# A change to a kernel

A Trainium2 kernel in raw Bass. Each change is traced through the code before it is run; then its result is given, and at the end why.

## The inputs

From the reference program:

~~~python
kernel_name = 'mk_decoder_postln_d1_seqx_r8_80f83f'
~~~

The reference program's inputs, by name, type and shape:

~~~text
x: float32 [16, 128, 128]
ctx_1024: float32 [16, 128, 128]
L0_attn_w_qkv: float32 [6, 128, 384]
L0_attn_w_out: float32 [6, 128, 128]
L0_attn_b_out: float32 [6, 128]
L0_attn_gamma: float32 [6, 128]
L0_attn_beta: float32 [6, 128]
L0_xattn_sa_wq: float32 [128, 128]
L0_xattn_sa_bq: float32 [128]
L0_xattn_sa_wk: float32 [128, 128]
L0_xattn_sa_bk: float32 [128]
L0_xattn_sa_wv: float32 [128, 128]
L0_xattn_sa_bv: float32 [128]
L0_xattn_sa_wo: float32 [128, 128]
L0_xattn_sa_bo: float32 [128]
L0_xattn_sa_g: float32 [128]
L0_xattn_sa_bt: float32 [128]
L0_xattn_ca_wq: float32 [128, 128]
L0_xattn_ca_bq: float32 [128]
L0_xattn_ca_wk: float32 [128, 128]
L0_xattn_ca_bk: float32 [128]
L0_xattn_ca_wv: float32 [128, 128]
L0_xattn_ca_bv: float32 [128]
L0_xattn_ca_wo: float32 [128, 128]
L0_xattn_ca_bo: float32 [128]
L0_xattn_ca_g: float32 [128]
L0_xattn_ca_bt: float32 [128]
L0_xattn_f_w1: float32 [128, 512]
L0_xattn_f_b1: float32 [512]
L0_xattn_f_w2: float32 [512, 128]
L0_xattn_f_b2: float32 [128]
L0_xattn_f_g: float32 [128]
L0_xattn_f_bt: float32 [128]
L0_ffn_router_w: float32 [8, 128]
L0_ffn_router_b: float32 [8]
L0_ffn_w1: float32 [8, 128, 512]
L0_ffn_b1: float32 [8, 512]
L0_ffn_w2: float32 [8, 512, 128]
L0_ffn_b2: float32 [8, 128]
L0_ffn_gamma: float32 [128]
L0_ffn_beta: float32 [128]
~~~

## The kernel

This version passes the check below. Parts that the changes do not touch are left out, as marked.

~~~python
from contextlib import ExitStack
import numpy as np
import concourse.bass as bass
from concourse import mybir
F32 = mybir.dt.float32
BF16 = mybir.dt.bfloat16
ALU = mybir.AluOpType
ACT = mybir.ActivationFunctionType
AX = mybir.AxisListType
P = 128
B = 16
DEPTH = 6
GB = 4
G = B // GB
W = GB * P
ITEMS = DEPTH * G
EPS = 1e-5
H = 16
DH = P // H
SIDES, TILES = 2, H // 2
PAIRS = 6
ROWS = PAIRS * DH
Q_PARTS = (0, 0, 0, 1, 1, 2)
K_PARTS = (0, 1, 2, 0, 1, 0)
OP = SIDES * ROWS
MAX_ROWS = slice(OP, OP + 3)
UNITS = 4
UT = TILES // UNITS
HALF = 2 * GB
ALL = 2 * B
VW = 32
MASKED = -3.0e38
SCALE = float(1.0 / np.sqrt(np.float32(DH)))
FC = 4
FFN_ITEMS = 2 * G
R_SA_BV, R_SA_BO, R_SA_G, R_SA_BT, R_CA_BV, R_CA_BO, R_CA_G, R_CA_BT = range(DEPTH, DEPTH + 8)
R_B2, R_G, R_BT = DEPTH + 8, DEPTH + 9, DEPTH + 10
NROWS = DEPTH + 14
C_BQ, C_BK, C_B1 = 2 * DEPTH, 2 * DEPTH + 1, 2 * DEPTH + 4
NCOLS = 2 * DEPTH + 4 + 2 * FC
class Names:
    pass
class Item:
    def __init__(self, n, layer, g):
        self.n, self.layer, self.g = n, layer, g
def at_least(eng, sem, count):
    if isinstance(count, int) and count <= 0:
        return
    eng.wait_ge(sem, count)
def wait_apart(eng, s, *waits):
    waits = [(sem, count if isinstance(count, int) else eng.snap(eng.to_reg(count))) for sem, count in waits]
    eng.wait_ge(s.ident_set, 2)
    for sem, count in waits:
        at_least(eng, sem, count)
def per_batch(ap):
    return ap.rearrange("p (b t) -> p b t", t=P)
def spread(ap, n):
    return ap.unsqueeze(2).to_broadcast([ap.shape[0], ap.shape[1], n])
def each_batch(ap, n=GB):
    return ap.unsqueeze(1).to_broadcast([ap.shape[0], n, ap.shape[1]])
def columns(b):
    return slice(b * P, b * P + P)
def group(g):
    return bass.ds(g * W, W)
def allocate(nc, ctx):
    def sb(name, shape, dt=F32):
        return ctx.enter_context(nc.sbuf_tensor(name, shape, dt))
# ... lines 68 to 76 left out
    m.row = sb("row", [P, NROWS, P])
    m.col = sb("col", [P, NCOLS])
    m.bq = sb("bq", [P, 2])
    m.ident = sb("ident", [P, P])
# ... lines 81 to 97 left out
    m.xT = sb("xT", [P, G, W])
# ... lines 99 to 101 left out
    m.v_self = sb("v_self", [P, B, P])
    m.v_cross = sb("v_cross", [P, B, P])
    m.v_pad = sb("v_pad", [P, 2, H, VW])
# ... lines 105 to 108 left out
    m.o_T = sb("o_T", [P, W])
# ... lines 110 to 122 left out
    at = 2 * (q_size + k_size)
    m.q_parts = half[:, at:at + parts_size].rearrange("p (a t) -> p a t", a=3)
    m.kp_self = half[:, at + parts_size:at + 2 * parts_size].rearrange("p (a t) -> p a t", a=3)
    at = at // 2 + parts_size
    m.prob = arena[:, at:at + UNITS * W].rearrange("p (u t) -> p u t", u=UNITS)
    m.hidden = arena[:, 0:2 * FC * W].rearrange("p (r c t) -> p r c t", r=2, c=FC)
    m.bank = [ctx.enter_context(nc.psum_tensor(f"bank{n}", [P, W], F32))[:, :] for n in range(8)]
    return m
def semaphores(nc, ctx):
    s = Names()
    def new(name):
        return ctx.enter_context(nc.semaphore(name))
# ... lines 135 to 148 left out
    s.ident_bf_set = new("ident_bf_set")
    s.half_set = new("half_set")
    s.mask_set = new("mask_set")
    s.v_pad_set = new("v_pad_set")
    s.zero_set = new("zero_set")
    s.ones_set = new("ones_set")
    s.ring_set = new("ring_set")
    s.bq_set = new("bq_set")
    s.bn_done = new("bn_done")
    s.mv_done = new("mv_done")
    s.veps_done = new("veps_done")
    s.rstd_done = new("rstd_done")
    s.nmean_done = new("nmean_done")
# ... lines 162 to 192 left out
    s.y_ready = new("y_ready")
    s.t_done = new("t_done")
    s.xT_ready = new("xT_ready")
    s.proj_done = new("proj_done")
    s.full_ready = new("full_ready")
# ... lines 198 to 201 left out
    s.v_ready = new("v_ready")
    s.v_pad_ready = new("v_pad_ready")
# ... lines 204 to 210 left out
    s.negmax_T_ready = new("negmax_T_ready")
    s.ST_done = new("ST_done")
    s.exp_done = new("exp_done")
    s.prob_masked = new("prob_masked")
    s.PV_done = new("PV_done")
    s.o_T_ready = new("o_T_ready")
    s.AT_done = new("AT_done")
    s.o_recip_ready = new("o_recip_ready")
    s.o_ready = new("o_ready")
# ... lines 220 to 226 left out
    s.a_nmean = new("a_nmean")
    s.a_rstd = new("a_rstd")
    s.a_nmr = new("a_nmr")
    s.a_norm = new("a_norm")
    s.a_scaled = new("a_scaled")
    s.a_shifted = new("a_shifted")
    s.y_next = new("y_next")
    s.f_base_ready = new("f_base_ready")
    s.f_D_done = new("f_D_done")
    s.f_relu = new("f_relu")
    s.f_H_done = new("f_H_done")
    s.f_sum = new("f_sum")
    s.f_bn1 = new("f_bn1")
# ... lines 240 to 255 left out
def stage(i, c, back):
    n = G * i + (c - back)
    if isinstance(n, int) and not 0 <= n < ITEMS:
        return None
    return Item(n=n, layer=i + (c - back) // G, g=(c - back) % G)
def slots(eng, slot):
    for c in range(2 + G):
        slot(0, c)
    with eng.Fori(1, DEPTH - 1) as i:
        for c in range(2, 2 + G):
            slot(i, c)
    for c in range(2, 2 + G):
        slot(DEPTH - 1, c)
T_CTX, T_X1, T_X2, T_FFN = 0, 4, 8, 12
M_CTX, M_SELF, M_CROSS = 0, 4, 12
V_CTX, V_SELF = 0, 4
PROJ = (2, 4)
SPILLS = 2 * SIDES * 3 * 16
LOADS = 3 * 16
def sync_program(sp, m, s, a):
    tokens = lambda dram, g: dram[GB * g:GB * g + GB].rearrange("b n d -> n b d")
    sp.dma_start(per_batch(m.xr[:, group(0)]), tokens(a.x, 0)).then_inc(s.x_in[0], 16)
    sp.dma_start(per_batch(m.y[:, group(0)]), tokens(a.context, 0)).then_inc(s.ctx_in[0], 16)
    sp.dma_start(m.col[:, :], a.cols).then_inc(s.cols_in, 16)
    sp.dma_start(m.w_att[:, :, :], a.w_att.rearrange("l d c -> d l c")).then_inc(s.w_att_in, 16)
    sp.dma_start(m.row[:, :, :], a.rows.rearrange("r (a d) -> a r d", a=1).to_broadcast([P, NROWS, P])).then_inc(s.rows_in, 16)
    for g in range(1, G):
        sp.dma_start(per_batch(m.y[:, group(g)]), tokens(a.context, g)).then_inc(s.ctx_in[g], 16)
        sp.dma_start(per_batch(m.xr[:, group(g)]), tokens(a.x, g)).then_inc(s.x_in[g], 16)
        if g == 1:
            sp.dma_start(m.w_qkv[:, :, :], a.w_qkv.rearrange("l d c -> d l c")).then_inc(s.w_qkv_in, 16)
    sp.dma_start(m.w_out[:, :, :], a.w_out.rearrange("l d c -> d l c")).then_inc(s.w_out_in, 16)
    sp.dma_start(m.x0[:, :].rearrange("p (b d) -> p b d", d=P), a.x.rearrange("b n d -> n b d")).then_inc(s.x_again, 16)
    sp.dma_start(m.w1[:, :, :], a.w1.rearrange("f d c -> d f c")).then_inc(s.w_ffn_in, 16)
    sp.dma_start(m.w2[:, :, :, :], a.w2.rearrange("f (c h) e -> h f c e", c=FC)).then_inc(s.w_ffn_in, 16)
    def spill(j, scratch, parts, order):
        for side in range(SIDES):
# ... lines 293 to 304 left out
    def load(j):
        ring = j % 2
        sp.wait_ge(s.spilled[j], SPILLS)
        for side in range(SIDES):
            sp.dma_start(m.q_op[ring][side * ROWS:side * ROWS + ROWS, :, side, :],
                         a.q_rows[j, side].rearrange("a (f i) t -> (a f) i t", i=TILES)).then_inc(s.op_loaded[ring], 16)
        sp.dma_start(m.k_op[ring][0:OP, :, :], a.k_rows[j].rearrange("s a (f i) t -> (s a f) i t", i=TILES))\
          .then_inc(s.op_loaded[ring], 16)
# ... lines 313 to 338 left out
def gpsimd_program(pool, m, s):
# ... lines 340 to 350 left out
    def norm(it):
# ... lines 352 to 354 left out
        pool.tensor_scalar(m.veps[:, g, :], m.mv[:, g, :, 1], EPS, None, ALU.add).then_inc(s.veps_done, 1)
        pool.tensor_scalar(m.nmean[:, g, :], m.mv[:, g, :, 0], -1.0, None, ALU.mult).then_inc(s.nmean_done, 1)
        pool.wait_ge(s.veps_done, n + 1)
        pool.tensor_tensor(m.rstd[:, g, :], m.veps[:, g, :], m.minus_half[:, :], ALU.pow).then_inc(s.rstd_done, 1)
# ... lines 359 to 365 left out
        xg = per_batch(m.xr[:, group(g)])
        pool.tensor_tensor(xg, xg, each_batch(m.row[:, it.layer, :]), ALU.add).then_inc(s.bias_added, 1)
    norm(stage(0, 0, 0))
    norm(stage(0, 1, 0))
    def slot(i, c):
# ... lines 371 to 380 left out
        if c == 1:
            pool.memset(m.v_pad[:, :, :, :], 0.0).then_inc(s.v_pad_set, 1)
            pool.wait_ge(s.v_pad_set, 1)
            pool.memset(m.v_pad[:, :, :, DH:DH + 1], 1.0).then_inc(s.v_pad_set, 1)
        if c == 2:
            pool.memset(m.q_zero, 0.0).then_inc(s.zero_set, 1)
        if c == 3:
            pool.wait_ge(s.bias_added, coming.n + 1)
            pool.memset(m.k_op[0][MAX_ROWS, :, :], 1.0).then_inc(s.ones_set, 1)
            pool.wait_ge(s.ones_set, 1)
    slots(pool, slot)
    for g in range(G):
        pool.wait_ge(s.b1_mv, GB * g + GB)
        if g == 0:
            pool.wait_ge(s.xn_ready, ITEMS)
        pool.tensor_scalar(m.veps[:, g, :], m.mv[:, g, :, 1], EPS, None, ALU.add).then_inc(s.b1_veps, 1)
        pool.tensor_scalar(m.nmean[:, g, :], m.mv[:, g, :, 0], -1.0, None, ALU.mult).then_inc(s.b1_nmean, 1)
        pool.wait_ge(s.b1_veps, g + 1)
        pool.tensor_tensor(m.rstd[:, g, :], m.veps[:, g, :], m.minus_half[:, :], ALU.pow).then_inc(s.b1_rstd, 1)
# ... lines 400 to 405 left out
    for g in range(G):
        pool.wait_ge(s.x1_ready, g + 1)
        pool.tensor_tensor(per_batch(m.y[:, group(g)]), per_batch(m.x0[:, group(g)]), each_batch(m.row[:, R_SA_BO, :]),
                           ALU.add).then_inc(s.y_ready, 1)
    pool.wait_ge(s.v_pad_set, 2)
    for n in range(ALL + 6):
        k = n - 2
        if 0 <= k < ALL:
            pool.wait_ge(s.v_ready, V_SELF + G if k < B else V_CTX + G)
            at_least(pool, s.PV_done, UNITS * (k - 1))
            v = (m.v_self, m.v_cross)[k // B]
            pool.tensor_copy(m.v_pad[:, k % 2, :, 0:DH], v[:, k % B, :].rearrange("p (h d) -> p h d", d=DH))\
                .then_inc(s.v_pad_ready, 1)
        for u in range(UNITS):
            if 0 <= k < B:
                pool.wait_ge(s.exp_done, UNITS * k + u + 1)
                prob = m.prob[:, u, :].rearrange("p (h t) -> p h t", t=P)
                pool.affine_select(out=prob, in_=prob, compare_op=ALU.is_ge, fill=0.0, base=0,
                                   pattern=[[0, GB], [1, P]], channel_multiplier=-1).then_inc(s.prob_masked, 1)
            gg = (n - 8) // GB
            if u == 3 and n % GB == 0 and 0 <= gg < 2 * G:
                g = gg % G
                pool.wait_ge(s.a_mv, GB * gg + GB)
                pool.tensor_scalar(m.veps[:, g, :], m.mv[:, g, :, 1], EPS, None, ALU.add).then_inc(s.a_veps, 1)
                pool.tensor_scalar(m.nmean[:, g, :], m.mv[:, g, :, 0], -1.0, None, ALU.mult).then_inc(s.a_nmean, 1)
                pool.wait_ge(s.a_veps, gg + 1)
                pool.tensor_tensor(m.rstd[:, g, :], m.veps[:, g, :], m.minus_half[:, :], ALU.pow).then_inc(s.a_rstd, 1)
                pool.wait_ge(s.a_nmean, gg + 1)
                pool.wait_ge(s.a_rstd, gg + 1)
                pool.tensor_tensor(m.nmr[:, g, :], m.nmean[:, g, :], m.rstd[:, g, :], ALU.mult).then_inc(s.a_nmr, 1)
            g = (n - 11) // GB
            if u == 1 and n % GB == 3 and 0 <= g < G:
                pool.wait_ge(s.t_done, T_X2 + g + 1)
                yg = per_batch(m.y[:, group(g)])
                pool.tensor_tensor(yg, yg, each_batch(m.row[:, R_CA_BO, :]), ALU.add).then_inc(s.y_next, 1)
        gg = (n - 9) // GB
        if n % GB == 1 and 0 <= gg < 2 * G:
            r_g, r_bt = ((R_SA_G, R_SA_BT), (R_CA_G, R_CA_BT))[gg // G]
            yg = per_batch(m.y[:, group(gg % G)])
            pool.wait_ge(s.a_norm, 2 * gg + 2)
            pool.tensor_tensor(yg, yg, each_batch(m.row[:, r_g, :]), ALU.mult).then_inc(s.a_scaled, 1)
            pool.wait_ge(s.a_scaled, gg + 1)
            pool.tensor_tensor(yg, yg, each_batch(m.row[:, r_bt, :]), ALU.add).then_inc(s.a_shifted, 1)
    for k in range(FFN_ITEMS + 2):
        if k < FFN_ITEMS:
            f, g = k // G, k % G
            yg, xg, bg = (per_batch(t[:, group(g)]) for t in (m.y, m.xr, m.x0))
            if f == 0:
                pool.wait_ge(s.a_shifted, G + g + 1)
            else:
                pool.wait_ge(s.f_out, k - G + 1)
            pool.tensor_tensor(xg, yg, each_batch(m.row[:, R_B2 + 3 * f, :]), ALU.add).then_inc(s.f_base_ready, 1)
            pool.tensor_tensor(bg, bg if f == 0 else yg, each_batch(m.row[:, R_BT + 3 * f, :]), ALU.add).then_inc(s.f_base_ready, 1)
        if 1 <= k <= FFN_ITEMS:
            j, g = k - 1, (k - 1) % G
            pool.wait_ge(s.f_mv1, GB * j + GB)
            pool.tensor_scalar(m.veps[:, g, :], m.mv[:, g, :, 1], EPS, None, ALU.add).then_inc(s.f_veps1, 1)
            pool.tensor_scalar(m.nmean[:, g, :], m.mv[:, g, :, 0], -1.0, None, ALU.mult).then_inc(s.f_nmean1, 1)
            pool.wait_ge(s.f_veps1, j + 1)
            pool.tensor_tensor(m.rstd[:, g, :], m.veps[:, g, :], m.minus_half[:, :], ALU.pow).then_inc(s.f_rstd1, 1)
            pool.wait_ge(s.f_nmean1, j + 1)
            pool.wait_ge(s.f_rstd1, j + 1)
            pool.tensor_tensor(m.nmr[:, g, :], m.nmean[:, g, :], m.rstd[:, g, :], ALU.mult).then_inc(s.f_nmr1, 1)
        if k >= 2:
            j, g = k - 2, (k - 2) % G
            pool.wait_ge(s.f_mv2, GB * j + GB)
            pool.tensor_scalar(m.veps[:, g, :], m.mv[:, g, :, 1], EPS, None, ALU.add).then_inc(s.f_veps2, 1)
            pool.tensor_scalar(m.nmean[:, g, :], m.mv[:, g, :, 0], -1.0, None, ALU.mult).then_inc(s.f_nmean2, 1)
            pool.wait_ge(s.f_veps2, j + 1)
            pool.tensor_tensor(m.rstd[:, g, :], m.veps[:, g, :], m.minus_half[:, :], ALU.pow).then_inc(s.f_rstd2, 1)
            pool.wait_ge(s.f_nmean2, j + 1)
            pool.wait_ge(s.f_rstd2, j + 1)
            pool.tensor_tensor(m.nmr[:, g, :], m.nmean[:, g, :], m.rstd[:, g, :], ALU.mult).then_inc(s.f_nmr2, 1)
def vector_program(dve, m, s):
    pT, pTQ, pQ, pK, pV, pM, pG, pF = m.bank
# ... lines 481 to 494 left out
    def first_rest(k, parts, g):
        dve.wait_ge(s.full_ready, k + 1)
        at_least(dve, s.parts_ready, k - 1)
        dve.tensor_tensor(m.rest[:, k % 2, :], m.full[:, k % 2, :], parts[:, 0, group(g)], ALU.subtract).then_inc(s.rest_ready, 1)
    def last_parts(k, parts, g):
        dve.wait_ge(s.rest_ready, k + 1)
        dve.tensor_copy(parts[:, 1, group(g)], m.rest[:, k % 2, :]).then_inc(s.mid_ready, 1)
        dve.wait_ge(s.mid_ready, k + 1)
        dve.tensor_tensor(parts[:, 2, group(g)], m.rest[:, k % 2, :], parts[:, 1, group(g)], ALU.subtract).then_inc(s.parts_ready, 1)
    def values(k, v, g, bias):
        dve.wait_ge(s.v_done, k + 1)
        dve.tensor_tensor(v[:, GB * g:GB * g + GB, :], per_batch(m.bank[3]), each_batch(m.row[:, bias, :]), ALU.add)\
           .then_inc(s.v_ready, 1)
# ... lines 508 to 526 left out
    for side in range(2):
        last = dve.tensor_scalar(m.bq[:, side:side + 1], m.col[:, C_BQ + 2 * side:C_BQ + 2 * side + 1], SCALE, None, ALU.mult)
# ... lines 529 to 537 left out
    def slot(i, c):
# ... lines 539 to 567 left out
        if one:
# ... lines 569 to 571 left out
            at_least(dve, s.G_done, n - 3)
            dve.tensor_tensor(per_batch(m.ms[:, g, :]), per_batch(pM), spread(m.rq[:, g, :], P), ALU.mult).then_inc(s.ms_ready, 1)
        if now:
            n, g = now.n, now.g
            dve.wait_ge(s.K_done, n + 1)
            at_least(dve, s.ek_ready, n - 3)
            dve.tensor_reduce(m.nkmax[:, g, :], per_batch(pK), AX.X, ALU.max, negate=True).then_inc(s.nkmax_ready, 1)
        if coming:
            stats(coming, first=isinstance(i, int) and i == 0 and c < 2)
# ... lines 581 to 591 left out
    for n in range(ALL + 5):
        for u in range(UNITS):
            if n < ALL:
                dve.wait_ge(s.S_done, UNITS * n + u + 1)
                at_least(dve, s.negmax_rest_ready, n - 1)
                dve.tensor_reduce(m.negmax[:, n % 2, GB * u:GB * u + GB], per_batch(m.bank[u % 2]), AX.X, ALU.max, negate=True)\
                   .then_inc(s.max_done, 1)
            k = n - 4
            if u == 1 and 0 <= k < ALL:
                o = m.bank[5].rearrange("p (h e) -> p h e", e=VW)
                dve.wait_ge(s.AT_done, k + 1)
                at_least(dve, s.o_ready, k - 1)
                dve.reciprocal(m.o_recip[:, k % 2, :].unsqueeze(2), o[:, :, DH:DH + 1]).then_inc(s.o_recip_ready, 1)
                dve.wait_ge(s.o_recip_ready, k + 1)
                at_least(dve, s.AO_done, k - 1)
                dve.tensor_tensor(m.o[:, k % 2, :].rearrange("p (s j d) -> p j s d", s=SIDES, d=DH),
                                  m.bank[5].rearrange("p (j s e) -> p j s e", s=SIDES, e=VW)[:, :, :, 0:DH],
                                  m.o_recip[:, k % 2, :].rearrange("p (j s) -> p j s", s=SIDES).unsqueeze(3)
                                  .to_broadcast([P, TILES, SIDES, DH]), ALU.mult).then_inc(s.o_ready, 1)
            gg = (n - 8) // GB
            g = gg % G
            if u == 1 and n % GB == 0 and 0 <= gg < 2 * G:
                dve.wait_ge(s.O_done, gg + 1)
                dve.wait_ge(*((s.y_ready, gg + 1) if gg < G else (s.y_next, gg - G + 1)))
                dve.tensor_tensor(m.y[:, group(g)], m.bank[7], m.y[:, group(g)], ALU.add).then_inc(s.y_added, 1)
            if u == 2 and n % GB == 0 and 0 <= gg < 2 * G:
                dve.wait_ge(s.y_added, gg + 1)
                if gg >= G:
                    dve.wait_ge(s.a_mv, GB * (gg - G) + GB)
                for b in range(GB):
                    last = dve.bn_stats(m.bn[:, g, b, :], m.y[:, columns(GB * g + b)])
                last.then_inc(s.a_bn, 1)
            if u == 3 and n % GB == 0 and 0 <= gg < 2 * G:
                dve.wait_ge(s.a_bn, gg + 1)
                if gg < G:
                    dve.wait_ge(s.b1_nmean, gg + 1)
                    dve.wait_ge(s.b1_veps, gg + 1)
                else:
                    dve.wait_ge(s.a_nmean, gg - G + 1)
                    dve.wait_ge(s.a_veps, gg - G + 1)
                for b in range(GB):
                    dve.bn_aggr(m.mv[:, g, b, :], m.bn[:, g, b, :]).then_inc(s.a_mv, 1)
            g = (n - 12) // GB
            if u == 0 and n % GB == 0 and 0 <= g < G:
                first_rest(M_CROSS + g, m.q_parts, g)
            if u == 1 and n % GB == 0 and 0 <= g < G:
                last_parts(M_CROSS + g, m.q_parts, g)
        if n < ALL:
            parts = m.negmax_parts[:, n % 2, :].rearrange("p (a h) -> p a h", a=3)
            neg, rest = m.negmax[:, n % 2, :], m.negmax_rest[:, n % 2, :]
            dve.wait_ge(s.max_done, UNITS * n + UNITS)
            at_least(dve, s.TM_done, n - 1)
            dve.tensor_copy(parts[:, 0, :], neg).then_inc(s.negmax_hi, 1)
# ... lines 645 to 651 left out
    for k in range(FFN_ITEMS + 1):
        if k < FFN_ITEMS:
            g = k % G
            dve.wait_ge(s.f_D_done, k + 1)
            dve.wait_ge(s.f_base_ready, 2 * k + 2)
            dve.tensor_tensor(m.xr[:, group(g)], m.bank[4 + k % 2], m.xr[:, group(g)], ALU.add).then_inc(s.f_sum, 1)
            dve.wait_ge(s.f_sum, k + 1)
            if k >= G:
# ... lines 660 to 668 left out
        if k >= 1:
            j, g = k - 1, (k - 1) % G
            dve.wait_ge(s.f_norm1, j + 1)
            xg = per_batch(m.xr[:, group(g)])
            dve.tensor_tensor(xg, xg, each_batch(m.row[:, R_G + 3 * (j // G), :]), ALU.mult).then_inc(s.f_scaled, 1)
            dve.wait_ge(s.f_scaled, j + 1)
            dve.tensor_tensor(m.xr[:, group(g)], m.xr[:, group(g)], m.x0[:, group(g)], ALU.add).then_inc(s.f_sum2, 1)
            dve.wait_ge(s.f_sum2, j + 1)
            dve.wait_ge(s.f_mv1, GB * j + GB)
            for b in range(GB):
                last = dve.bn_stats(m.bn[:, g, b, :], m.xr[:, columns(GB * g + b)])
            last.then_inc(s.f_bn2, 1)
            dve.wait_ge(s.f_bn2, j + 1)
            for b in range(GB):
                dve.bn_aggr(m.mv[:, g, b, :], m.bn[:, g, b, :]).then_inc(s.f_mv2, 1)
def scalar_program(act, m, s):
    pT, pTQ, pQ, pK, pV, pM, pG, pF = m.bank
    def transposed(t, bank=0):
        act.wait_ge(s.t_done, t + 1)
        act.activation(m.xT[:, t % G, :], m.bank[bank], ACT.Copy).then_inc(s.xT_ready, 1)
    def first_part(k, bank, part, bias, scale):
        act.wait_ge(s.proj_done, k + 1)
        at_least(act, s.rest_ready, k - 1)
        act.activation(m.full[:, k % 2, :], m.bank[bank], ACT.Identity, bias=bias, scale=scale)
        act.activation(part, m.bank[bank], ACT.Identity, bias=bias, scale=scale).then_inc(s.full_ready, 1)
    act.wait_ge(s.cols_in, 16)
    for g in range(G):
        transposed(T_CTX + g)
        first_part(M_CTX + g, PROJ[g % 2], m.kp_cross[:, 0, group(g)], m.col[:, C_BK + 2:C_BK + 3], 1.0)
    def slot(i, c):
        now, one = (stage(i, c, back) for back in (0, 1))
        if now:
            n, g = now.n, now.g
            wait_apart(act, s, (s.T_done, n + 1), (s.V_done, n - 3))
            act.activation(m.hT[:, g, :], pT, ACT.Identity, bias=m.col[:, bass.ds(DEPTH + now.layer, 1)],
                           scale=m.col[:, bass.ds(now.layer, 1)]).then_inc(s.hT_ready, 1)
            act.wait_ge(s.nqmax_ready, n + 1)
            at_least(act, s.TQ_done, n - 3)
# ... lines 707 to 718 left out
        if one:
            n, g = one.n, one.g
            act.wait_ge(s.G_done, n + 1)
            at_least(act, s.F_done, n - 3)
            act.activation(m.gs[:, g, :], pG, ACT.Copy).then_inc(s.gs_ready, 1)
        if now:
            n, g = now.n, now.g
            act.wait_ge(s.V_done, n + 1)
            at_least(act, s.F_done, n - 3)
            act.activation(m.vT[:, g, :], pV, ACT.Copy).then_inc(s.vT_ready, 1)
        if isinstance(i, int) and i == DEPTH - 1 and c >= G:
            if c == G:
# ... lines 731 to 735 left out
    def self_step(g):
        if g < G:
            transposed(T_X1 + g)
        if g:
            first_part(M_SELF + 2 * g - 2, PROJ[0], m.q_parts[:, 0, group(g - 1)], m.bq[:, 0:1], SCALE)
            first_part(M_SELF + 2 * g - 1, PROJ[1], m.kp_self[:, 0, group(g - 1)], m.col[:, C_BK:C_BK + 1], 1.0)
    slots(act, slot)
    for g in range(2, G + 1):
        self_step(g)
    act.wait_ge(s.F_done, ITEMS)
    for n in range(ALL + 6):
        for u in range(UNITS):
            k = n - 2
            if 0 <= k < ALL:
                act.wait_ge(s.ST_done, UNITS * k + u + 1)
                at_least(act, s.PV_done, UNITS * (k - 1) + u + 1)
                act.activation(m.prob[:, u, :], m.bank[2 + u % 2], ACT.Exp).then_inc(s.exp_done, 1)
            g = (n - 9) // GB
            if u in (1, 2) and n % GB == 1 and 0 <= g < 2 * G:
                act.wait_ge(s.a_nmr, g + 1)
                for b in range(2 * u - 2, 2 * u):
                    yb = m.y[:, columns(GB * (g % G) + b)]
                    last = act.activation(yb, yb, ACT.Identity, bias=m.nmr[:, g % G, b:b + 1], scale=m.rstd[:, g % G, b:b + 1])
                last.then_inc(s.a_norm, 1)
            g = (n - 11) // GB
            if u == 0 and n % GB == 3 and 0 <= g < G:
                transposed(T_X2 + g, 5)
            g = (n - 12) // GB
            if u == 0 and n % GB == 0 and 0 <= g < G:
                act.wait_ge(s.spilled[g], SPILLS)
                first_part(M_CROSS + g, 4, m.q_parts[:, 0, group(g)], m.bq[:, 1:2], SCALE)
            k = n - 1
            if u == 1 and 0 <= k < ALL:
                act.wait_ge(s.TM_done, k + 1)
                at_least(act, s.max_loaded[k % 2], 16 * (k // 2))
                act.activation(m.negmax_T[:, k % 2, :], m.bank[4].bitcast(BF16)[0:3 * H, 0:P], ACT.Copy).then_inc(s.negmax_T_ready, 1)
                act.wait_ge(s.negmax_T_ready, k + 1)
                at_least(act, s.ST_done, UNITS * (k - 7))
                act.dma_start(m.q_op[k // GB % 2][MAX_ROWS, :, :, columns(k % GB)].rearrange("a j s t -> a (j s) t"),
                              m.negmax_T[:, k % 2, :]).then_inc(s.max_loaded[k % 2], 16)
        k = n - 3
        if 0 <= k < ALL:
            act.wait_ge(s.PV_done, UNITS * k + UNITS)
            at_least(act, s.AT_done, k)
            act.activation(m.o_T[:, :], m.bank[6], ACT.Copy).then_inc(s.o_T_ready, 1)
        g = (n - 7) // GB
        if n % GB == 3 and 0 <= g < 2 * G:
            act.wait_ge(s.AO_done, GB * g + GB)
            at_least(act, s.O_done, g)
            act.activation(m.att_T[:, :], m.bank[7], ACT.Copy).then_inc(s.att_T_ready, 1)
    for k in range(FFN_ITEMS + 2):
        if k < FFN_ITEMS:
            f = k // G
            act.wait_ge(s.t_done, T_FFN + k + 1)
            act.activation(m.xT[:, k % G, :], m.bank[6 + k % 2], ACT.Copy).then_inc(s.xT_ready, 1)
            for c in range(FC):
                act.wait_ge(s.f_H_done, FC * k + c + 1)
                if k >= 2:
                    act.wait_ge(s.f_D_done, k - 1)
# ... lines 795 to 803 left out
        if k >= 2:
            j, g = k - 2, (k - 2) % G
            act.wait_ge(s.f_nmr2, j + 1)
            act.wait_ge(s.t_done, T_FFN + j + 1)
            act.wait_ge(s.f_base_ready, 2 * j + 2)
            for b in range(GB):
# ... lines 810 to 812 left out
def tensor_program(pe, m, s):
    pT, pTQ, pQ, pK, pV, pM, pG, pF = m.bank
    def transpose(t, src, g, bank=0):
        at_least(pe, s.xT_ready, t)
        for b in range(GB):
            last = pe.transpose(m.bank[bank][:, columns(b)], src[:, columns(GB * g + b)], m.ident[:, :])
        last.then_inc(s.t_done, 1)
    def project(k, t, w, bank=None):
        pe.wait_ge(s.xT_ready, t + 1)
        at_least(pe, s.full_ready, k - 1)
        pe.matmul(m.bank[PROJ[k % 2] if bank is None else bank], m.w_att[:, w, :], m.xT[:, t % G, :], start=True, stop=True).then_inc(s.proj_done, 1)
    def values(k, t, w):
        at_least(pe, s.v_ready, k)
        for b in range(GB):
            last = pe.matmul(m.bank[3][:, columns(b)], m.xT[:, t % G, columns(b)], m.w_att[:, w, :], start=True, stop=True)
        last.then_inc(s.v_done, 1)
# ... lines 829 to 905 left out
    def self_step(g):
        if g < G:
            pe.wait_ge(s.x1_ready, g + 1)
            transpose(T_X1 + g, m.x0, g)
        if g:
            project(M_SELF + 2 * g - 2, T_X1 + g - 1, 0)
            project(M_SELF + 2 * g - 1, T_X1 + g - 1, 1)
            values(V_SELF + g - 1, T_X1 + g - 1, 2)
    slots(pe, slot)
    for g in range(2, G + 1):
        self_step(g)
    pe.wait_ge(s.full_ready, M_SELF + 2 * G)
    pe.wait_ge(s.v_ready, V_SELF + G)
    pe.wait_ge(s.mask_set, 2)
    pe.wait_ge(s.ident_bf_set, 2)
# ... lines 921 to 924 left out
    def scores(n, u):
        q, k, t, bank = m.q_op[n // GB % 2], m.k_op[n // GB % 2], columns(n % GB), m.bank[u % 2]
        at_least(pe, s.max_done, UNITS * n + u - 1)
        if n < B:
            pe.matmul(bank, m.ident_bf[:, :], m.mask[:, :, :], start=True, stop=False, skip_group_check=True)
        for jj in range(UT):
            for side in range(SIDES):
                j = UT * u + jj
                last = pe.matmul(bank[:, columns(SIDES * jj + side)], q[0:OP, j, side, t], k[0:OP, j, t],
                                 start=n >= B, stop=True, skip_group_check=True)
        last.then_inc(s.S_done, 1)
    def scores_T(n, u):
        q, k, t, bank = m.q_op[n // GB % 2], m.k_op[n // GB % 2], columns(n % GB), m.bank[2 + u % 2]
        at_least(pe, s.exp_done, UNITS * n + u - 1)
        for jj in range(UT):
            j = UT * u + jj
            last = pe.matmul(bank[:, 2 * P * jj:2 * P * jj + 2 * P], k[0:OP + 3, j, t], q[0:OP + 3, j, :, t], start=True, stop=True)
        last.then_inc(s.ST_done, 1)
    def weighted(n, u):
        pe.wait_ge(s.prob_masked if n < B else s.exp_done, UNITS * n + u + 1)
        for jj in range(UT):
            for side in range(SIDES):
                at = SIDES * jj + side
                last = pe.matmul(m.bank[6][VW * at:VW * at + VW, columns(u)], m.v_pad[:, n % 2, TILES * side + UT * u + jj, :],
                                 m.prob[:, u, columns(at)], start=True, stop=True)
        last.then_inc(s.PV_done, 1)
    for n in range(ALL + 5):
        for u in range(UNITS):
            if n < ALL:
                if u == 0 and n % GB == 0:
                    pe.wait_ge(s.op_loaded[n // GB % 2], LOADS * (n // HALF + 1))
                scores(n, u)
            k = n - 2
            if 0 <= k < ALL:
                if u == 0:
                    pe.wait_ge(s.max_loaded[k % 2], 16 * (k // 2 + 1))
                scores_T(k, u)
            k = n - 3
            if 0 <= k < ALL:
                if u == 0:
                    pe.wait_ge(s.v_pad_ready, k + 1)
                    at_least(pe, s.o_T_ready, k)
                weighted(k, u)
            g = (n - 8) // GB
            if u == 0 and n % GB == 0 and 0 <= g < 2 * G:
                pe.wait_ge(s.att_T_ready, g + 1)
                for b in range(GB):
                    last = pe.matmul(m.bank[7][:, columns(b)], m.att_T[:, columns(b)], m.w_att[:, 4 * (g // G) + 3, :],
                                     start=True, stop=True)
                last.then_inc(s.O_done, 1)
            k = n - 1
            if u == 1 and 0 <= k < ALL:
                pe.wait_ge(s.negmax_lo, k + 1)
                at_least(pe, s.negmax_T_ready, k)
                if 12 <= n < 12 + B and n % GB == 0:
                    pe.wait_ge(s.full_ready, M_CROSS + (n - 12) // GB + 1)
                pe.transpose(m.bank[4].bitcast(BF16)[0:3 * H, 0:P], m.negmax_parts[:, k % 2, :], m.ident_bf[:, :]).then_inc(s.TM_done, 1)
            k = n - 4
            if u == 1 and 0 <= k < ALL:
                pe.wait_ge(s.o_T_ready, k + 1)
                at_least(pe, s.o_ready, k)
                if 11 <= n < 11 + B and n % GB == 3:
                    pe.wait_ge(s.xT_ready, T_X2 + (n - 11) // GB + 1)
                for at in range(UNITS):
                    last = pe.transpose(m.bank[5][:, columns(at)], m.o_T[:, columns(at)], m.ident[:, :])
                last.then_inc(s.AT_done, 1)
            g = (n - 11) // GB
            if u == 2 and n % GB == 3 and 0 <= g < G:
                pe.wait_ge(s.negmax_T_ready, n)
                project(M_CROSS + g, T_X2 + g, 4, 4)
        k = n - 4
        if 0 <= k < ALL:
            pe.wait_ge(s.o_ready, k + 1)
            if k % GB == 0:
                at_least(pe, s.y_added, k // GB)
            pe.transpose(m.bank[7][:, columns(k % GB)], m.o[:, k % 2, :], m.ident[:, :]).then_inc(s.AO_done, 1)
        g = (n - 10) // GB
        if n % GB == 2 and 0 <= g < G:
            pe.wait_ge(s.a_shifted, g + 1)
            transpose(T_X2 + g, m.y, g, 5)
    pe.wait_ge(s.y_added, 2 * G)
    pe.wait_ge(s.w_ffn_in, 32)
    for k in range(FFN_ITEMS + 1):
        if k < FFN_ITEMS:
            f, g = k // G, k % G
            if f == 0:
                pe.wait_ge(s.a_shifted, G + g + 1)
            else:
                pe.wait_ge(s.f_out, g + 1)
            if k >= 2:
                pe.wait_ge(s.xT_ready, T_FFN + k - 1)
            for b in range(GB):
                last = pe.transpose(m.bank[6 + k % 2][:, columns(b)], m.y[:, columns(GB * g + b)], m.ident[:, :])
            last.then_inc(s.t_done, 1)
        if k:
            j = k - 1
            pe.wait_ge(s.f_relu, FC * j + FC)
            if j >= 2:
                pe.wait_ge(s.f_sum, j - 1)
# ... lines 1024 to 1028 left out
        if k < FFN_ITEMS:
            pe.wait_ge(s.xT_ready, T_FFN + k + 1)
            for c in range(FC):
                at_least(pe, s.f_relu, FC * (k - 1) + c + 1)
                pe.matmul(m.bank[c], m.w1[:, f, columns(c)], m.xT[:, g, :], start=True, stop=True).then_inc(s.f_H_done, 1)
def decoder_kernel(nc, x, context, w_qkv, w_out, w_att, w1, w2, rows, cols, q_rows, k_rows, out):
    a = Names()
# ... lines 1036 to 1042 left out
        def _(sp):
            sync_program(sp, m, s, a)
        @block.gpsimd
        def _(pool):
            gpsimd_program(pool, m, s)
        @block.vector
        def _(dve):
            vector_program(dve, m, s)
        @block.scalar
        def _(act):
            scalar_program(act, m, s)
        @block.tensor
        def _(pe):
            tensor_program(pe, m, s)
def kernel(**inputs):
# ... lines 1058 to 1061 left out
    def by_feature(w):
        w = _np.asarray(w)
        return w.reshape(w.shape[:-1] + (SIDES, TILES, DH)).swapaxes(-1, -2).reshape(w.shape)
    v = {k: _np.asarray(a) for k, a in inputs.items()}
    att, xat, ffn = "L0_attn_", "L0_xattn_", "L0_ffn_"
    arrays = {
# ... lines 1068 to 1074 left out
        "w2": _np.stack([v[xat + "f_w2"], v[ffn + "w2"][0]]),
        "rows": _np.concatenate([v[att + "b_out"]] + [v[f"{xat}{p}_{n}"][None] for p in ("sa", "ca") for n in ("bv", "bo", "g", "bt")]
                                + [v[xat + n][None] for n in ("f_b2", "f_g", "f_bt")]
                                + [v[ffn + "b2"][0:1], v[ffn + "gamma"][None], v[ffn + "beta"][None]]),
        "cols": _np.concatenate([v[att + "gamma"].T, v[att + "beta"].T]
                                + [by_feature(v[f"{xat}{p}_b{n}"])[:, None] for p in ("sa", "ca") for n in "qk"]
                                + [v[xat + "f_b1"].reshape(FC, P).T, v[ffn + "b1"][0].reshape(FC, P).T], axis=1),
    }
    nc = _bacc.Bacc("TRN2", target_bir_lowering=False, num_devices=1)
    args = []
    arrays = {f"in_{name}": _np.ascontiguousarray(array) for name, array in arrays.items()}
    for name, array in arrays.items():
        args.append(nc.dram_tensor(name, array.shape, _mybir.dt.from_np(array.dtype), kind="ExternalInput").ap())
    for name in ("q_rows", "k_rows"):
        args.append(nc.dram_tensor(name, (2 * G, SIDES, PAIRS, DH * TILES, W), _mybir.dt.bfloat16, kind="Internal").ap())
    args.append(nc.dram_tensor("out", (B, P, P), _mybir.dt.float32, kind="ExternalOutput").ap())
# ... lines 1091 to 1094 left out
~~~

## The check

Each version is built for the chip and then run in the instruction-level simulator with its race detector on. The run must end, and the outputs must be finite and agree with the reference within bounds. A version can fail by a data race, a semaphore race, a deadlock, NaN or inf, wrong values, a read of memory that it has not written, or a refusal by the build. The simulator fills memory that was never written with NaN and refuses most reads of bytes that still belong to an earlier tile.

## Change 1, to the kernel above

~~~diff
--- before.py
+++ after.py
@@ -37,7 +37,8 @@
 R_B2, R_G, R_BT = DEPTH + 8, DEPTH + 9, DEPTH + 10
 NROWS = DEPTH + 14
 C_BQ, C_BK, C_B1 = 2 * DEPTH, 2 * DEPTH + 1, 2 * DEPTH + 4
-NCOLS = 2 * DEPTH + 4 + 2 * FC
+C_SA_G, C_SA_BT = C_B1 + 2 * FC, C_B1 + 2 * FC + 1
+NCOLS = C_SA_BT + 1
 class Names:
     pass
 class Item:
@@ -58,6 +59,9 @@
     return ap.unsqueeze(2).to_broadcast([ap.shape[0], ap.shape[1], n])
 def each_batch(ap, n=GB):
     return ap.unsqueeze(1).to_broadcast([ap.shape[0], n, ap.shape[1]])
+def unit_at(n, u, lag):
+    k, v = divmod(UNITS * n + u - lag, UNITS)
+    return (k, v) if 0 <= k < ALL else (-1, 0)
 def columns(b):
     return slice(b * P, b * P + P)
 def group(g):
@@ -152,6 +156,7 @@
     s.v_pad_set = new("v_pad_set")
     s.zero_set = new("zero_set")
     s.ones_set = new("ones_set")
+    s.shift_set = new("shift_set")
     s.ring_set = new("ring_set")
     s.bq_set = new("bq_set")
     s.bn_done = new("bn_done")
@@ -230,7 +235,6 @@
     s.a_norm = new("a_norm")
     s.a_scaled = new("a_scaled")
     s.a_shifted = new("a_shifted")
-    s.y_next = new("y_next")
     s.f_base_ready = new("f_base_ready")
     s.f_D_done = new("f_D_done")
     s.f_relu = new("f_relu")
@@ -270,6 +274,7 @@
 M_CTX, M_SELF, M_CROSS = 0, 4, 12
 V_CTX, V_SELF = 0, 4
 PROJ = (2, 4)
+LAG_T, LAG_V = 10, 13
 SPILLS = 2 * SIDES * 3 * 16
 LOADS = 3 * 16
 def sync_program(sp, m, s, a):
@@ -388,6 +393,8 @@
             pool.wait_ge(s.bias_added, coming.n + 1)
             pool.memset(m.k_op[0][MAX_ROWS, :, :], 1.0).then_inc(s.ones_set, 1)
             pool.wait_ge(s.ones_set, 1)
+        if c == 4:
+            pool.tensor_tensor(m.row[:, R_SA_BT, :], m.row[:, R_SA_BT, :], m.row[:, R_CA_BO, :], ALU.add).then_inc(s.shift_set, 1)
     slots(pool, slot)
     for g in range(G):
         pool.wait_ge(s.b1_mv, GB * g + GB)
@@ -409,21 +416,22 @@
                            ALU.add).then_inc(s.y_ready, 1)
     pool.wait_ge(s.v_pad_set, 2)
     for n in range(ALL + 6):
-        k = n - 2
-        if 0 <= k < ALL:
-            pool.wait_ge(s.v_ready, V_SELF + G if k < B else V_CTX + G)
-            at_least(pool, s.PV_done, UNITS * (k - 1))
-            v = (m.v_self, m.v_cross)[k // B]
-            pool.tensor_copy(m.v_pad[:, k % 2, :, 0:DH], v[:, k % B, :].rearrange("p (h d) -> p h d", d=DH))\
-                .then_inc(s.v_pad_ready, 1)
         for u in range(UNITS):
+            k, v = unit_at(n, u, LAG_T)
             if 0 <= k < B:
-                pool.wait_ge(s.exp_done, UNITS * k + u + 1)
-                prob = m.prob[:, u, :].rearrange("p (h t) -> p h t", t=P)
+                pool.wait_ge(s.exp_done, UNITS * k + v + 1)
+                prob = m.prob[:, v, :].rearrange("p (h t) -> p h t", t=P)
                 pool.affine_select(out=prob, in_=prob, compare_op=ALU.is_ge, fill=0.0, base=0,
                                    pattern=[[0, GB], [1, P]], channel_multiplier=-1).then_inc(s.prob_masked, 1)
+            k = n - 2
+            if u == 2 and 0 <= k < ALL:
+                pool.wait_ge(s.v_ready, V_SELF + G if k < B else V_CTX + G)
+                at_least(pool, s.PV_done, UNITS * (k - 1))
+                v = (m.v_self, m.v_cross)[k // B]
+                pool.tensor_copy(m.v_pad[:, k % 2, :, 0:DH], v[:, k % B, :].rearrange("p (h d) -> p h d", d=DH))\
+                    .then_inc(s.v_pad_ready, 1)
             gg = (n - 8) // GB
-            if u == 3 and n % GB == 0 and 0 <= gg < 2 * G:
+            if u == 2 and n % GB == 0 and 0 <= gg < 2 * G:
                 g = gg % G
                 pool.wait_ge(s.a_mv, GB * gg + GB)
                 pool.tensor_scalar(m.veps[:, g, :], m.mv[:, g, :, 1], EPS, None, ALU.add).then_inc(s.a_veps, 1)
@@ -433,19 +441,19 @@
                 pool.wait_ge(s.a_nmean, gg + 1)
                 pool.wait_ge(s.a_rstd, gg + 1)
                 pool.tensor_tensor(m.nmr[:, g, :], m.nmean[:, g, :], m.rstd[:, g, :], ALU.mult).then_inc(s.a_nmr, 1)
-            g = (n - 11) // GB
-            if u == 1 and n % GB == 3 and 0 <= g < G:
-                pool.wait_ge(s.t_done, T_X2 + g + 1)
-                yg = per_batch(m.y[:, group(g)])
-                pool.tensor_tensor(yg, yg, each_batch(m.row[:, R_CA_BO, :]), ALU.add).then_inc(s.y_next, 1)
-        gg = (n - 9) // GB
-        if n % GB == 1 and 0 <= gg < 2 * G:
-            r_g, r_bt = ((R_SA_G, R_SA_BT), (R_CA_G, R_CA_BT))[gg // G]
-            yg = per_batch(m.y[:, group(gg % G)])
-            pool.wait_ge(s.a_norm, 2 * gg + 2)
-            pool.tensor_tensor(yg, yg, each_batch(m.row[:, r_g, :]), ALU.mult).then_inc(s.a_scaled, 1)
-            pool.wait_ge(s.a_scaled, gg + 1)
-            pool.tensor_tensor(yg, yg, each_batch(m.row[:, r_bt, :]), ALU.add).then_inc(s.a_shifted, 1)
+            gg = (n - 9) // GB
+            if n % GB == (2 if gg < G else 1) and 0 <= gg < 2 * G:
+                r_g, r_bt = ((R_SA_G, R_SA_BT), (R_CA_G, R_CA_BT))[gg // G]
+                yg = per_batch(m.y[:, group(gg % G)])
+                if u == 1:
+                    pool.wait_ge(s.a_norm, 2 * gg + 2)
+                    if gg < G:
+                        pool.wait_ge(s.shift_set, 1)
+                        pool.wait_ge(s.t_done, T_X2 + gg + 1)
+                    pool.tensor_tensor(yg, yg, each_batch(m.row[:, r_g, :]), ALU.mult).then_inc(s.a_scaled, 1)
+                if u == 3:
+                    pool.wait_ge(s.a_scaled, gg + 1)
+                    pool.tensor_tensor(yg, yg, each_batch(m.row[:, r_bt, :]), ALU.add).then_inc(s.a_shifted, 1)
     for k in range(FFN_ITEMS + 2):
         if k < FFN_ITEMS:
             f, g = k // G, k % G
@@ -597,22 +605,22 @@
                 dve.tensor_reduce(m.negmax[:, n % 2, GB * u:GB * u + GB], per_batch(m.bank[u % 2]), AX.X, ALU.max, negate=True)\
                    .then_inc(s.max_done, 1)
             k = n - 4
-            if u == 1 and 0 <= k < ALL:
-                o = m.bank[5].rearrange("p (h e) -> p h e", e=VW)
+            if u == 2 and 0 <= k < ALL:
+                o = m.bank[4].rearrange("p (h e) -> p h e", e=VW)
                 dve.wait_ge(s.AT_done, k + 1)
                 at_least(dve, s.o_ready, k - 1)
                 dve.reciprocal(m.o_recip[:, k % 2, :].unsqueeze(2), o[:, :, DH:DH + 1]).then_inc(s.o_recip_ready, 1)
                 dve.wait_ge(s.o_recip_ready, k + 1)
                 at_least(dve, s.AO_done, k - 1)
                 dve.tensor_tensor(m.o[:, k % 2, :].rearrange("p (s j d) -> p j s d", s=SIDES, d=DH),
-                                  m.bank[5].rearrange("p (j s e) -> p j s e", s=SIDES, e=VW)[:, :, :, 0:DH],
+                                  m.bank[4].rearrange("p (j s e) -> p j s e", s=SIDES, e=VW)[:, :, :, 0:DH],
                                   m.o_recip[:, k % 2, :].rearrange("p (j s) -> p j s", s=SIDES).unsqueeze(3)
                                   .to_broadcast([P, TILES, SIDES, DH]), ALU.mult).then_inc(s.o_ready, 1)
             gg = (n - 8) // GB
             g = gg % G
             if u == 1 and n % GB == 0 and 0 <= gg < 2 * G:
                 dve.wait_ge(s.O_done, gg + 1)
-                dve.wait_ge(*((s.y_ready, gg + 1) if gg < G else (s.y_next, gg - G + 1)))
+                dve.wait_ge(*((s.y_ready, gg + 1) if gg < G else (s.a_shifted, gg - G + 1)))
                 dve.tensor_tensor(m.y[:, group(g)], m.bank[7], m.y[:, group(g)], ALU.add).then_inc(s.y_added, 1)
             if u == 2 and n % GB == 0 and 0 <= gg < 2 * G:
                 dve.wait_ge(s.y_added, gg + 1)
@@ -621,7 +629,6 @@
                 for b in range(GB):
                     last = dve.bn_stats(m.bn[:, g, b, :], m.y[:, columns(GB * g + b)])
                 last.then_inc(s.a_bn, 1)
-            if u == 3 and n % GB == 0 and 0 <= gg < 2 * G:
                 dve.wait_ge(s.a_bn, gg + 1)
                 if gg < G:
                     dve.wait_ge(s.b1_nmean, gg + 1)
@@ -631,10 +638,10 @@
                     dve.wait_ge(s.a_veps, gg - G + 1)
                 for b in range(GB):
                     dve.bn_aggr(m.mv[:, g, b, :], m.bn[:, g, b, :]).then_inc(s.a_mv, 1)
-            g = (n - 12) // GB
-            if u == 0 and n % GB == 0 and 0 <= g < G:
+            g = (n - 11) // GB
+            if u == 1 and n % GB == 3 and 0 <= g < G:
                 first_rest(M_CROSS + g, m.q_parts, g)
-            if u == 1 and n % GB == 0 and 0 <= g < G:
+            if u == 2 and n % GB == 3 and 0 <= g < G:
                 last_parts(M_CROSS + g, m.q_parts, g)
         if n < ALL:
             parts = m.negmax_parts[:, n % 2, :].rearrange("p (a h) -> p a h", a=3)
@@ -683,9 +690,9 @@
                 dve.bn_aggr(m.mv[:, g, b, :], m.bn[:, g, b, :]).then_inc(s.f_mv2, 1)
 def scalar_program(act, m, s):
     pT, pTQ, pQ, pK, pV, pM, pG, pF = m.bank
-    def transposed(t, bank=0):
+    def transposed(t):
         act.wait_ge(s.t_done, t + 1)
-        act.activation(m.xT[:, t % G, :], m.bank[bank], ACT.Copy).then_inc(s.xT_ready, 1)
+        act.activation(m.xT[:, t % G, :], m.bank[0], ACT.Copy).then_inc(s.xT_ready, 1)
     def first_part(k, bank, part, bias, scale):
         act.wait_ge(s.proj_done, k + 1)
         at_least(act, s.rest_ready, k - 1)
@@ -745,23 +752,25 @@
     act.wait_ge(s.F_done, ITEMS)
     for n in range(ALL + 6):
         for u in range(UNITS):
-            k = n - 2
-            if 0 <= k < ALL:
-                act.wait_ge(s.ST_done, UNITS * k + u + 1)
-                at_least(act, s.PV_done, UNITS * (k - 1) + u + 1)
-                act.activation(m.prob[:, u, :], m.bank[2 + u % 2], ACT.Exp).then_inc(s.exp_done, 1)
+            k, v = unit_at(n, u, LAG_T)
+            if k >= 0:
+                act.wait_ge(s.ST_done, UNITS * k + v + 1)
+                at_least(act, s.PV_done, UNITS * (k - 1) + v + 1)
+                act.activation(m.prob[:, v, :], m.bank[2 + v % 2], ACT.Exp).then_inc(s.exp_done, 1)
             g = (n - 9) // GB
-            if u in (1, 2) and n % GB == 1 and 0 <= g < 2 * G:
+            if u in (0, 1) and n % GB == 1 and 0 <= g < 2 * G:
                 act.wait_ge(s.a_nmr, g + 1)
-                for b in range(2 * u - 2, 2 * u):
+                for b in range(2 * u, 2 * u + 2):
                     yb = m.y[:, columns(GB * (g % G) + b)]
                     last = act.activation(yb, yb, ACT.Identity, bias=m.nmr[:, g % G, b:b + 1], scale=m.rstd[:, g % G, b:b + 1])
                 last.then_inc(s.a_norm, 1)
+            g = (n - 10) // GB
+            if u == 0 and n % GB == 2 and 0 <= g < G:
+                act.wait_ge(s.t_done, T_X2 + g + 1)
+                act.activation(m.xT[:, g, :], m.bank[4], ACT.Identity, bias=m.col[:, C_SA_BT:C_SA_BT + 1],
+                               scale=m.col[:, C_SA_G:C_SA_G + 1]).then_inc(s.xT_ready, 1)
             g = (n - 11) // GB
             if u == 0 and n % GB == 3 and 0 <= g < G:
-                transposed(T_X2 + g, 5)
-            g = (n - 12) // GB
-            if u == 0 and n % GB == 0 and 0 <= g < G:
                 act.wait_ge(s.spilled[g], SPILLS)
                 first_part(M_CROSS + g, 4, m.q_parts[:, 0, group(g)], m.bq[:, 1:2], SCALE)
             k = n - 1
@@ -773,11 +782,12 @@
                 at_least(act, s.ST_done, UNITS * (k - 7))
                 act.dma_start(m.q_op[k // GB % 2][MAX_ROWS, :, :, columns(k % GB)].rearrange("a j s t -> a (j s) t"),
                               m.negmax_T[:, k % 2, :]).then_inc(s.max_loaded[k % 2], 16)
-        k = n - 3
-        if 0 <= k < ALL:
-            act.wait_ge(s.PV_done, UNITS * k + UNITS)
-            at_least(act, s.AT_done, k)
-            act.activation(m.o_T[:, :], m.bank[6], ACT.Copy).then_inc(s.o_T_ready, 1)
+            for k, when, part in ((n - 3, 3, 0), (n - 4, 1, 1)):
+                if u == when and 0 <= k < ALL:
+                    act.wait_ge(s.PV_done, UNITS * k + 2 * part + 2)
+                    at_least(act, s.AT_done, k)
+                    units = slice(2 * P * part, 2 * P * part + 2 * P)
+                    act.activation(m.o_T[:, units], m.bank[6 - part][:, 0:2 * P], ACT.Copy).then_inc(s.o_T_ready, 1)
         g = (n - 7) // GB
         if n % GB == 3 and 0 <= g < 2 * G:
             act.wait_ge(s.AO_done, GB * g + GB)
@@ -945,7 +955,7 @@
         for jj in range(UT):
             for side in range(SIDES):
                 at = SIDES * jj + side
-                last = pe.matmul(m.bank[6][VW * at:VW * at + VW, columns(u)], m.v_pad[:, n % 2, TILES * side + UT * u + jj, :],
+                last = pe.matmul(m.bank[6 - u // 2][VW * at:VW * at + VW, columns(u % 2)], m.v_pad[:, n % 2, TILES * side + UT * u + jj, :],
                                  m.prob[:, u, columns(at)], start=True, stop=True)
         last.then_inc(s.PV_done, 1)
     for n in range(ALL + 5):
@@ -954,17 +964,17 @@
                 if u == 0 and n % GB == 0:
                     pe.wait_ge(s.op_loaded[n // GB % 2], LOADS * (n // HALF + 1))
                 scores(n, u)
-            k = n - 2
-            if 0 <= k < ALL:
-                if u == 0:
+            k, v = unit_at(n, u, LAG_T)
+            if k >= 0:
+                if v == 0:
                     pe.wait_ge(s.max_loaded[k % 2], 16 * (k // 2 + 1))
-                scores_T(k, u)
-            k = n - 3
-            if 0 <= k < ALL:
-                if u == 0:
+                scores_T(k, v)
+            k, v = unit_at(n, u, LAG_V)
+            if k >= 0:
+                if v == 0:
                     pe.wait_ge(s.v_pad_ready, k + 1)
-                    at_least(pe, s.o_T_ready, k)
-                weighted(k, u)
+                at_least(pe, s.o_T_ready, 2 * (k - 1) + v // 2 + 1)
+                weighted(k, v)
             g = (n - 8) // GB
             if u == 0 and n % GB == 0 and 0 <= g < 2 * G:
                 pe.wait_ge(s.att_T_ready, g + 1)
@@ -976,32 +986,32 @@
             if u == 1 and 0 <= k < ALL:
                 pe.wait_ge(s.negmax_lo, k + 1)
                 at_least(pe, s.negmax_T_ready, k)
-                if 12 <= n < 12 + B and n % GB == 0:
-                    pe.wait_ge(s.full_ready, M_CROSS + (n - 12) // GB + 1)
+                at_least(pe, s.o_ready, n - 4)
+                if 10 <= n < 10 + B and n % GB == 2:
+                    pe.wait_ge(s.xT_ready, T_X2 + (n - 10) // GB + 1)
+                if 11 <= n < 11 + B and n % GB == 3:
+                    pe.wait_ge(s.full_ready, M_CROSS + (n - 11) // GB + 1)
                 pe.transpose(m.bank[4].bitcast(BF16)[0:3 * H, 0:P], m.negmax_parts[:, k % 2, :], m.ident_bf[:, :]).then_inc(s.TM_done, 1)
             k = n - 4
-            if u == 1 and 0 <= k < ALL:
-                pe.wait_ge(s.o_T_ready, k + 1)
-                at_least(pe, s.o_ready, k)
-                if 11 <= n < 11 + B and n % GB == 3:
-                    pe.wait_ge(s.xT_ready, T_X2 + (n - 11) // GB + 1)
+            if u == 2 and 0 <= k < ALL:
+                pe.wait_ge(s.o_T_ready, 2 * k + 2)
+                pe.wait_ge(s.negmax_T_ready, min(n, ALL))
                 for at in range(UNITS):
-                    last = pe.transpose(m.bank[5][:, columns(at)], m.o_T[:, columns(at)], m.ident[:, :])
+                    last = pe.transpose(m.bank[4][:, columns(at)], m.o_T[:, columns(at)], m.ident[:, :])
                 last.then_inc(s.AT_done, 1)
-            g = (n - 11) // GB
-            if u == 2 and n % GB == 3 and 0 <= g < G:
-                pe.wait_ge(s.negmax_T_ready, n)
-                project(M_CROSS + g, T_X2 + g, 4, 4)
         k = n - 4
         if 0 <= k < ALL:
             pe.wait_ge(s.o_ready, k + 1)
             if k % GB == 0:
                 at_least(pe, s.y_added, k // GB)
             pe.transpose(m.bank[7][:, columns(k % GB)], m.o[:, k % 2, :], m.ident[:, :]).then_inc(s.AO_done, 1)
+        g = (n - 9) // GB
+        if n % GB == 1 and 0 <= g < G:
+            pe.wait_ge(s.a_norm, 2 * g + 2)
+            transpose(T_X2 + g, m.y, g, 4)
         g = (n - 10) // GB
         if n % GB == 2 and 0 <= g < G:
-            pe.wait_ge(s.a_shifted, g + 1)
-            transpose(T_X2 + g, m.y, g, 5)
+            project(M_CROSS + g, T_X2 + g, 4, 4)
     pe.wait_ge(s.y_added, 2 * G)
     pe.wait_ge(s.w_ffn_in, 32)
     for k in range(FFN_ITEMS + 1):
@@ -1078,7 +1088,8 @@
                                 + [v[ffn + "b2"][0:1], v[ffn + "gamma"][None], v[ffn + "beta"][None]]),
         "cols": _np.concatenate([v[att + "gamma"].T, v[att + "beta"].T]
                                 + [by_feature(v[f"{xat}{p}_b{n}"])[:, None] for p in ("sa", "ca") for n in "qk"]
-                                + [v[xat + "f_b1"].reshape(FC, P).T, v[ffn + "b1"][0].reshape(FC, P).T], axis=1),
+                                + [v[xat + "f_b1"].reshape(FC, P).T, v[ffn + "b1"][0].reshape(FC, P).T]
+                                + [v[f"{xat}sa_{n}"][:, None] for n in ("g", "bt")], axis=1),
     }
     nc = _bacc.Bacc("TRN2", target_bir_lowering=False, num_devices=1)
     args = []
~~~

### Trace

1. Hunks in order.
- Constants: C_SA_G=24, C_SA_BT=25, NCOLS=26.
- `unit_at(n,u,lag)`.
- Semaphore `shift_set` added, `y_next` removed.
- LAG_T=10, LAG_V=13.
- gpsimd slot c==4: R_SA_BT row += R_CA_BO row.
- gpsimd main loop: mask at LAG_T, `v_pad` copy at u==2, rstd chain at u==2, scale at u==1 and shift at u==3, on n%4==2 for the self half.
- Vector: normalised o read from bank 4 at u==2; `a_shifted` replaces `y_next`; `bn_aggr` at u==2; `first_rest`/`last_parts` at n%4==3.
- Scalar: exp at LAG_T, norm at u 0 and 1, xT by scale/bias from bank 4, `o_T` in two halves from banks 6 and 5.
- Tensor: PV split over banks 6 and 5, AT into bank 4 at u==2, T_X2 transpose at n%4==1 and projection at n%4==2 into bank 4.
- Host: two more columns in `cols`.

2. Columns. 12+4+8+2=26 equals NCOLS; sa_g lands at 24, sa_bt at 25, both `[P,1]`. `act.wait_ge(s.cols_in, 16)` precedes their read. After transposition the feature is the partition, so `scale=m.col[...C_SA_G...]`, `bias=m.col[...C_SA_BT...]` form gamma*norm+beta, matching the ScalarE formula. The semaphore total does not grow.

3. Row shift. Is the addition made exactly once? `slots` calls c==4 for i=0, inside Fori, and for i=5, so a repeat would add R_CA_BO several times. The head of the gpsimd slot is left out. The neighbouring c==3 line reads `coming.n`; if `coming` runs ahead of the slot, as the two `norm(stage(0, ...))` calls before it suggest, it would be None at i=5, c=3 (n at least 24), so some early return must stand there. The c==1 memsets also belong to i=0. The printed lines show no repeat, but they do not exclude one entirely. The rows have landed because gpsimd uses `m.row` in `bias_added` earlier. Nothing else printed reads these two rows, and `shift_set` is awaited before use.

4. Score pipeline. 4n+u-10 gives (n-2,0) at u=2; 4n+u-13 gives (n-3,0) at u=1. First ST is at n=2,u=2; last PV is slot 140, n=35,u=0, within range(37). Exp(k,v), slot 4k+v+10, waits PV(k-1,v), slot 4k+v+9: earlier. `scores_T(k,0)` at n=k+2,u2 waits for the max DMA issued at n=k+1,u1: earlier. The mask at the exp slot precedes PV by three slots. `unit_at` yields -1 outside the range.

5. `v_pad`. Copy k=6 at n=8,u2 waits PV_done 20, whose last increment is PV(4,3) at slot 32, n=8,u0. PV(6,0) at n=9,u1 waits `v_pad_ready` 7. No cycle, and the two buffers are protected.

6. `o_T` halves. Order on the scalar engine: part 0 of k=0 (n=3,u3), part 1 of k=0 (n=4,u1), part 0 of k=1 (n=4,u3), so counts 1, 2, 3 match. Part 0 waits PV_done 4k+2, part 1 4k+4. PV units 0,1 use bank 6 columns 0:256, units 2,3 bank 5 columns 0:256; the copy offsets agree. Overwriting waits `2 * (k - 1) + v // 2 + 1`: v=0 needs part 0 of k-1, v=2 needs part 1. For k=0 the counts are at most 0 and are skipped. `o_T` itself is rewritten after `AT_done` k; AT(k-1) is at n=k+3,u2, before part 0 at u3.

7. Bank 4, four uses. TM at (n,1) waits `o_ready` n-4, so vector has read AT of n-1. AT at (n,2) waits `negmax_T_ready` n, so scalar has read TM; beyond n=32 min gives 32. AO waits `o_ready` k+1 before the tail of n, so the T_X2 transpose at n=9 finds the bank free. Scalar reads it at (10,0), and TM at (10,1) waits `xT_ready` 9. AT(10) is read before AO(10) passes; the projection follows. Scalar reads it at (11,0), and TM at (11,1) waits `full_ready` 13. Group 3 is n=21, 22, 23, inside both guards. Without a TM (n≥33), the previous AO's `o_ready` protects AT.

8. Does that chain deadlock? Scalar (10,0) first waits ST slot 40, issued at tensor (10,0), before TM. Scalar (11,0) waits `spilled[g]` and `proj_done` 13, issued at the end of tensor n=10. Vector (11,1) waits `full_ready` 13 while tensor (11,1) needs only earlier vector work. At n=8 the AT wait sits at vector u2, and tensor (8,2) needs max_done 33 from u0 plus scalar work of (8,1). All point backward. The sync lines that drive the spills are partly left out.

9. y, self half. Vector adds at (8,1), bn at u2; gpsimd chain (8,2); scalar norm (9,0),(9,1), two `a_norm` increments. Tensor transposes after `a_norm` 2, at the end of n=9. gpsimd at (10,1) waits `t_done` T_X2+1 before overwriting y, so no write meets the transpose's read. The shift at u3 waits `a_scaled`. Its predicate hits n=10, 14, 18, 22, then n=25, 29, 33, 37; the loop ends at 37. `a_shifted` 1 is awaited by vector at n=24. Value: gamma*norm+beta+ca_bo, equal to the former shift followed by `y_next`.

10. Statistics buffers. Moving `bn_aggr` to u2 retains the `a_bn`, `b1_*` and `a_*` waits. `nmr` for gg≥4 is rewritten after gpsimd itself waited `a_norm` of gg-4, so scalar had read it.

11. xT slots. Slot g is rewritten at n=10+4g after `t_done`; the Trainium skill's TensorE page says matmuls complete in program order, so the earlier T_X1 readers are finished. Count 9+g is as before.

12. Phase boundaries. Bank 5 was `pM`, read by vector for `ms`; tensor's G step consumes those, though its lines are left out. At the end, `o_T_ready` 64 releases banks 5 and 6 and AO's `o_ready` releases bank 4 before the FFN. The PSUM page of the Trainium skill makes different engines on one bank × quadrant collide; the waits in steps 6 and 7 separate them.

13. Weighing. No printed schedule fault remains. The riskiest new access is bank 4 shared by TM, AT, transpose and projection, closed by the waits of step 7, among them `at_least(pe, s.o_ready, n - 4)` and `pe.wait_ge(s.negmax_T_ready, min(n, ALL))`. The residual doubt is the unseen guard around c==4, which would show as wrong values. The forecast is a pass.

Verdict before the run: it passes the check (chance of passing: 83 in 100).

### Result

The version passed the check.

## Why change 1 passed

A near version failed with a data race:

~~~text
PsumBankConflict: PSUM bank conflict (core 0): Activation READ(bank6) and the earlier PE WRITE(bank6) both use PSUM bank 6, partitions 0-31, and nothing orders them: the earlier instruction is PE instruction #804 and engine Activation is only synchronized with PE instructions through #803.
Prior Instruction I-5343 :  PE Matmult wait:S[prob_masked]>=3 out=[dt.float32@bank6_set+256:[[512, 32], [1, 128]]] in=[dt.float32@arena_set+19456:[[22528, 128], [1, 128]], dt.float32@v_pad_set+128:[[1024, 128], [1, 32]]] start_tensor_calc=True stop_tensor_calc=True tile_size=(128, 32) tile_position=(0, 0) 
[cut]
~~~

From that version to this one (the hunks that bear on the fault; 6 others are left out):

~~~diff
--- before.py
+++ after.py
@@ -788,5 +788,5 @@
                     at_least(act, s.AT_done, k)
                     units = slice(2 * P * part, 2 * P * part + 2 * P)
-                    act.activation(m.o_T[:, units], m.bank[6][:, units], ACT.Copy).then_inc(s.o_T_ready, 1)
+                    act.activation(m.o_T[:, units], m.bank[6 - part][:, 0:2 * P], ACT.Copy).then_inc(s.o_T_ready, 1)
         g = (n - 7) // GB
         if n % GB == 3 and 0 <= g < 2 * G:
@@ -956,5 +956,5 @@
             for side in range(SIDES):
                 at = SIDES * jj + side
-                last = pe.matmul(m.bank[6][VW * at:VW * at + VW, columns(u)], m.v_pad[:, n % 2, TILES * side + UT * u + jj, :],
+                last = pe.matmul(m.bank[6 - u // 2][VW * at:VW * at + VW, columns(u % 2)], m.v_pad[:, n % 2, TILES * side + UT * u + jj, :],
                                  m.prob[:, u, columns(at)], start=True, stop=True)
         last.then_inc(s.PV_done, 1)
~~~

The tightest place is the split `o_T` copy. Part 0 waits only `UNITS * k + 2 * part + 2`, that is PV_done 4k+2, so scalar may read while tensor issues PV units 2 and 3 of the same k.

The pass rests on `m.bank[6 - u // 2]` in `weighted` and `m.bank[6 - part][:, 0:2 * P]` in the copy. Units 0 and 1 go to bank 6, units 2 and 3 to bank 5. Rewriting each bank waits `2 * (k - 1) + v // 2 + 1`: v=0 needs part 0 of k-1, v=2 needs part 1.

The near version kept all four units in bank 6. Its message names a PE write at `bank6_set+256`, waiting `prob_masked` >= 3: unit 2 of n=0, `columns(2)`, partitions 0-31. The Activation read is likely part 0, columns 0:256, synchronized only through PE #803, the PE instruction just before it. In the printed order that is likely the last matmul of `scores_T(1, 1)`, whose ST_done scalar awaits for its exp, since `scores(3, 3)` and `scores_T(1, 1)` stand between unit 1 and unit 2. The columns are disjoint, but the bank and quadrant are shared.

The deciding rule is in the message, and the PSUM page of the Trainium skill agrees: two engines on one bank × quadrant collide even at disjoint columns.

Before change 1 one copy waited PV_done 4k+4, and the next unit 0, of k+1, waited `o_T_ready` k+1, so scalar's read of bank 6 and tensor's PV writes to it never overlapped.

The trace in hindsight. Step 6 decided it: it lists bank 6 for units 0,1, bank 5 for units 2,3, and both waits. It does not name the pair that overlaps, part 0's read beside unit 2's write; step 12 cites the collision rule but credits "the waits in steps 6 and 7", and for that pair the bank split is the protection. Step 13 looked to bank 4 as the riskiest place.



Step 3 rested on an unseen early return and on an unseen wait for the rows; step 8 on spill lines partly left out; step 12 on left-out G lines. The simulator pass settles these doubts for the checker. It says nothing about a chip, which was not run.

To carry over. When a PSUM evacuation is split so that one half is read before the remaining matmuls finish, check that the halves lie in different banks (or quadrants), since disjoint columns of one bank still collide. Then check that each bank's next write waits for its own half's copy.
